# A change to a kernel

A Trainium2 kernel in raw Bass. Each change is traced through the code before it is run; then its result is given, and at the end why.

## The inputs

The reference program's inputs, by name, type and shape:

~~~text
x: float32 [12500, 256]
src: int32 [200000]
dst: int32 [200000]
L0_gnn_W: float32 [256, 512]
L0_gnn_b: float32 [256]
L0_ffn_router_w: float32 [8, 256]
L0_ffn_w1: float32 [8, 256, 256]
L0_ffn_b1: float32 [8, 256]
L0_ffn_w2: float32 [8, 256, 256]
L0_ffn_b2: float32 [8, 256]
~~~

## The kernel

This version passes the check below. Parts that the changes do not touch are left out, as marked.

~~~python
import concourse.bass as bass
from concourse import mybir
from concourse.alu_op_type import AluOpType as ALU
from contextlib import ExitStack
P = 128
N = 12500
D = 256
E = 8
EDGES = 200000
T = (N + P - 1) // P
TAIL = N - (T - 1) * P
NP = T * P
CH = 125
NCH = EDGES // CH
GC = 32
NG = NCH // GC
BITS = 7
EXP0 = 16
POW0 = 4 * 6 + 1
KEPT = 70
LATE = 4
ND = NG // 2
LAG = 2
IB = ND - LAG
PA = ND + 1
KP, KR = 100, 4
H1, H2 = 4, 25
TP = H1 * H2
assert TP >= T
KEY = 16384
B = 7
NB = T // B
G = E * (E - 1) // 2
NT = (N + G * (P - 1)) // P
AHEAD = 4
NW = (NT + AHEAD - 1) // AHEAD
EBITS = 3
ROW = D + 4
PADID = NP - 1
DEPTH = 8
BLK = 9
PAIRS = T // 2
LBANK = [2, 3, 6, 7]
TBANK = [0, 1, 4, 5]
PBANK = [4, 5, 0, 1, 6, 7]
RG = 28
ROUTED = [(n, min(RG, T - n)) for n in range(0, T, RG)]
PIECES = [(n, B) for n in range(0, T - B, B)] + [(91, 4), (95, 3)]
TURNED = [(n, t, min(2, first + more - t)) for n, (first, more) in enumerate(PIECES) for t in range(first, first + more, 2)]
OB = 7
SCALE = 64.0
EPS = 1e-5
def gathered(n):
    return 16 * sum(PIECES[k][1] for k in range(n % 2, n + 1, 2))
def turned(t):
    return sum(at < t for _, at, _ in TURNED)
class Count:
    def __init__(self, eng, sem):
        self.eng, self.sem, self.base, self.n = eng, sem, 0, 0
    def start(self, base):
        self.base, self.n = base, 0
    def done(self, instruction):
        instruction.then_inc(self.sem, 1)
        self.n += 1
    def settle(self):
        self.eng.wait_ge(self.sem, self.base + self.n)
def gnn_moe(nc, x, src_cols, edge_rows, wg, bg, rw, w1, b1, w2, b2, out):
    f32, f16, bf16, i32, u16, u8 = (mybir.dt.float32, mybir.dt.float16, mybir.dt.bfloat16, mybir.dt.int32, mybir.dt.uint16,
                               mybir.dt.uint8)
    ACT = mybir.ActivationFunctionType
    AX = mybir.AxisListType
    ds = bass.ds
    SIZE = {f32: 4, i32: 4, f16: 2, bf16: 2, u16: 2}
    agg_rows = nc.dram_tensor("agg_rows", [NP + P, D], f32).ap()
    tok_rows = nc.dram_tensor("tok_rows", [NP, ROW], f32).ap()
    key_rows = nc.dram_tensor("key_rows", [NCH, 2 * CH], i32).ap()
    ctx = ExitStack()
    with ctx:
        def sb(name, shape, dt):
            return ctx.enter_context(nc.sbuf_tensor(name, shape, dt))
        def sem(name):
            return ctx.enter_context(nc.semaphore(name))
        big = sb("big", [P, T * D * 4], u8)
        w1s = [[sb(f"w1s{w}{c}", [P, E, D], f16) for c in range(2)] for w in range(2)]
        w2s = [[sb(f"w2s{w}{c}", [P, E, D], f16) for c in range(2)] for w in range(2)]
        wgs = sb("wgs", [P, 2, 2, 2 * D], f16)
        rws = sb("rws", [P, 2, E], f32)
        b1s = sb("b1s", [P, E, 2], f32)
# ... lines 89 to 126 left out
        arena_bytes = 70656
        arena = sb("arena", [P, arena_bytes], u8)
        class Arena:
            def __init__(self, base, size):
                self.at, self.base, self.size = 0, base, size
            def take(self, shape, dt):
                n = SIZE[dt]
                for s in shape[1:]:
                    n *= s
                a = self.base[0:shape[0], self.at:self.at + n].bitcast(dt)
                self.at += (n + 31) // 32 * 32
                assert self.at <= self.size, self.at
                names = "abcdef"[:len(shape) - 1]
                if len(names) > 1:
                    a = a.rearrange(f"p ({' '.join(names)}) -> p {' '.join(names)}",
                                    **{k: s for k, s in zip(names, shape[1:])})
                return a
        xs = Arena(big, T * D * 4).take([P, T, D], f32)
        one = Arena(arena, arena_bytes)
        lo7 = one.take([CH, NCH], bf16)
        hi1 = one.take([CH, NCH], bf16)
        hi2 = one.take([CH, NCH], bf16)
        prep = Arena(arena, arena_bytes)
        prep.at = one.at
        src_rows = prep.take([P, NCH], i32)
        srcs = src_rows[0:CH, :]
        part = prep.take([CH, NCH], i32)
        quot = prep.take([CH, NCH], i32)
        oh_lo = one.take([CH, GC, P, 2], bf16)
        oh_hi = one.take([CH, GC, TP, 2], bf16)
        oh_1 = one.take([CH, GC, H1, 2], bf16)
        oh_2 = one.take([CH, GC, H2, 2], bf16)
        weigh = one.take([CH, GC, H1, 2], bf16)
        iota = one.take([P, P, 2], bf16)
        xn = one.take([P, 2, 2, D], f32)
        xh = one.take([P, 2, 2 * D], f16)
        xl = one.take([P, 2, 2 * D], f16)
        pb = one.take([P, 2, 2 * D], f32)
        wst = one.take([P, 2, 2 * D], f32)
        wgf = wst.rearrange("p k d -> p (k d)")
        onesh = one.take([P, P], f16)
        brow = one.take([P, D], f16)
        bpart = xn[0:1, 0, :, :].rearrange("p a d -> p (a d)").bitcast(f16)[:, 0:3 * D].rearrange("p (n d) -> p n d", d=D)
        brest = pb[0:1, 0, 0:D]
        late = Arena(big, T * D * 4)
        late.at = KEPT * D * 4
        vbuf = late.take([P, NG, T], f32)
        two = Arena(arena, arena_bytes)
        t32 = Arena(arena, arena_bytes).take([P, 2, B, D], f32)
        er = two.take([P, 2, B, 2 * CH], i32)
        found = two.take([P, B, CH], f32)
        wm = two.take([P, B], f32)
        wmi = two.take([P, B], i32)
        wabs = two.take([P, B], f32)
        pg = two.take([P, 2, B, D], f32)
# ... lines 182 to 199 left out
        base = three.take([64, T], bf16)
# ... lines 201 to 225 left out
        bank = [ctx.enter_context(nc.psum_tensor(f"bank{i}", [P, 512], f32)) for i in range(8)]
# ... lines 227 to 231 left out
        w_prep = sem("w_prep")
        zeroed, iota_ready, consts_ready = sem("zeroed"), sem("iota_ready"), sem("consts_ready")
        pool_done, vec_done, act_done = sem("pool_done"), sem("vec_done"), sem("act_done")
        self_taken = sem("self_taken")
        std_ready, ln_ready, var_ready = sem("std_ready"), sem("ln_ready"), sem("var_ready")
        onehots_ready, onehots_used = sem("onehots_ready"), sem("onehots_used")
        xn_ready, xt_ready, xh_ready, xl_ready = sem("xn_ready"), sem("xt_ready"), sem("xh_ready"), sem("xl_ready")
        rest_ready, w_high = sem("rest_ready"), sem("w_high")
        g_ready, self_added, agg_copied = sem("g_ready"), sem("self_added"), sem("agg_copied")
        brow_zeroed, bparts_ready, s_brows = sem("brow_zeroed"), sem("bparts_ready"), sem("s_brows")
        agg_stored = [sem("agg_stored0"), sem("agg_stored1")]
        s_brow = sem("s_brow")
        cid_ready, scaled = sem("cid_ready"), sem("scaled")
        quot_ready, hi1_ready, linear_high = sem("quot_ready"), sem("hi1_ready"), sem("linear_high")
        er_full = [sem("er_full0"), sem("er_full1")]
        er_used, gat_ready = sem("er_used"), sem("gat_ready")
        consts3_ready = sem("consts3_ready")
        s_b2, b2_scaled = sem("s_b2"), sem("b2_scaled")
        pg_full = [sem("pg_full0"), sem("pg_full1")]
        pg_used = sem("pg_used")
        t_ready, tt_ready, ttc_ready, lg_ready = sem("t_ready"), sem("tt_ready"), sem("ttc_ready"), sem("lg_ready")
        ttl_ready, rw_ready = sem("ttl_ready"), sem("rw_ready")
        rows_stored = [sem("rows_stored0"), sem("rows_stored1")]
# ... lines 255 to 273 left out
        def key_part(rows, q):
            return rows[q * KP * KR:(q + 1) * KP * KR, :].rearrange("(p r) c -> p (r c)", r=KR)
        def tokens(a, t, n):
            return a[ds(t * P, n * P), :].rearrange("(s p) d -> p s d", p=P)
        def tile(i, u, d):
            return i + (u + d) // DEPTH, (u + d) % DEPTH
        def wait_tile(eng, semaphore, i, u, more):
            count = i * DEPTH + (u + more)
            if not isinstance(count, int) or count > 0:
                eng.wait_ge(semaphore, count)
# ... lines 284 to 303 left out
        def word(eng, k):
            return eng.value_load(tab[0:1, ds(k, 1)])
        def load_experts(eng, known, i, u):
            k = u // AHEAD
            if u % AHEAD == 0 and u < NT:
                known[k] = word(eng, i * (DEPTH // AHEAD) + k)
        def experts_of(known, u):
            codes = known[u // AHEAD] >> (2 * EBITS * (u % AHEAD))
            return [codes & (E - 1), (codes >> EBITS) & (E - 1)]
        @block.sync
        def _(sp):
            def load_x(c):
                sp.dma_start(xs[:, c * x_chunk:(c + 1) * x_chunk, :], tokens(x, c * x_chunk, x_chunk)).then_inc(s_x[c], 16)
            def load_late(c):
                first = KEPT + c * LATE
                n = min(LATE, T - 1 - first)
                sp.dma_start(xs[:, first:first + n, :], tokens(x, first, n)).then_inc(s_late[c], 16)
                if first + n == T - 1:
                    sp.dma_start(xs[0:TAIL, T - 1, :], x[(T - 1) * P:N, :]).then_inc(s_late[c], 16)
            sp.dma_start(src_rows, src_cols).then_inc(s_src, 16)
            sp.wait_ge(s_src, 16)
            sp.dma_start(bgs[:, :], bg.rearrange("(a d) -> a d", a=1).broadcast_to([P, D])).then_inc(s_small, 16)
            load_x(0)
            sp.dma_start(wgf, wg).then_inc(s_wg, 16)
# ... lines 328 to 340 left out
            def load_weight(w, e, k):
                sp.dma_start(wst[:, k, :].rearrange("p (c f) -> p c f", c=2),
                             w[ds(e, 1), :, :].rearrange("e (c k) f -> k (e c) f", k=P)).then_inc(s_wst[k], 16)
            def store_agg(i, k):
                sp.wait_ge(agg_copied, i + 1)
                sp.dma_start(agg_rows[ds(2 * i * P, 2 * P), :].rearrange("(k p) d -> p k d", p=P),
                             pb[:, k, :].rearrange("p (k d) -> p k d", k=2)).then_inc(agg_stored[k], 16)
            def store_and_load(i, k, w, e):
                store_agg(i, k)
                sp.wait_ge(w_prep, i - IB)
                load_weight(w, e, k)
# ... lines 352 to 376 left out
            sp.dma_start(b2t.rearrange("p e d -> p (e d)"),
                         b2.rearrange("(a e) d -> a (e d)", a=1).broadcast_to([P, E * D])).then_inc(s_b2, 16)
            for n, (first, more) in enumerate(PIECES):
                sp.wait_ge(t_ready, first + more)
                sp.dma_start(tok_rows[first * P:(first + more) * P, 0:D].rearrange("(s p) d -> p s d", p=P),
                             t32[:, n % 2, 0:more, :]).then_inc(rows_stored[n % 2], 16)
            sp.wait_ge(meta_ready, 1)
            sp.dma_start(tok_rows[:, D:ROW].rearrange("(t p) m -> p t m", p=P), meta[:, :, :]).then_inc(meta_stored, 16)
            for k in range(DEPTH):
                sp.wait_ge(out_stored[k], 16 * len(range(k, NT, DEPTH)))
        @block.gpsimd
        def _(pool):
            did = Count(pool, pool_done)
            gp = nc.gpsimd
            gp.iota(iota, [[1, P], [0, 2]], 0, 0, allow_small_or_imprecise_dtypes=True).then_inc(iota_ready, 1)
            gp.memset(brow, 0.0).then_inc(brow_zeroed, 1)
            for j in range(GC):
                gp.memset(weigh.rearrange("p (g c) h q -> p g c h q", g=2)[:, :, j // 2, :, j % 2],
                          2.0 ** (BITS * j + EXP0 - 127)).then_inc(iota_ready, 1)
            gp.memset(onesh, 1.0).then_inc(consts_ready, 1)
            did.done(gp.iota(pow2[:, :].bitcast(f32), [[4, NG]], POW0, 0, allow_small_or_imprecise_dtypes=True))
            gp.memset(eps[:, :], EPS).then_inc(iota_ready, 1)
            did.done(gp.memset(minus1[:, :], -1.0))
            gp.iota(nid[:, :], [[P, T]], 0, 1, allow_small_or_imprecise_dtypes=True).then_inc(consts_ready, 1)
            did.done(gp.memset(ident[:, :], 0.0))
            did.done(gp.memset(identh[:, :], 0.0))
            did.done(gp.memset(nidenth[:, :], 0.0))
            did.done(gp.memset(idents[:, :], 0.0))
            did.settle()
            gp.tensor_scalar(pow2[:, :], pow2[:, :].bitcast(f32), float(1 << 23), None, ALU.mult).then_inc(consts_ready, 1)
            for m, v in ((ident, 1.0), (identh, 1.0), (nidenth, -1.0), (idents, SCALE)):
                gp.affine_select(out=m[:, :], in_=m[:, :], compare_op=ALU.not_equal, fill=v, base=0,
                                 pattern=[[-1, P]], channel_multiplier=1).then_inc(consts_ready, 1)
            gp.iota(kcode, [[KEY, CH]], KEY, 0).then_inc(consts3_ready, 1)
            def early_norm(p, k):
                of = ds(2 * p, 2)
# ... lines 413 to 421 left out
                did.settle()
                gp.tensor_tensor(nmr[:, of], negm[:, k, :], rstd[:, of], ALU.mult).then_inc(ln_ready, 1)
            did.done(gp.memset(tri, 1.0))
            gp.memset(ones, 1.0).then_inc(consts3_ready, 1)
            did.done(gp.memset(qr[:, :], 1.0))
            did.settle()
            gp.memset(qr[0:32, :], float(P)).then_inc(consts3_ready, 1)
            gp.iota(iota2[:, :, :], [[1, P], [0, 2]], 0, 0, allow_small_or_imprecise_dtypes=True).then_inc(consts3_ready, 1)
            gp.iota(tval[:, :], [[1, T]], 0, 0, allow_small_or_imprecise_dtypes=True).then_inc(consts3_ready, 1)
            did.done(gp.memset(identg[:, :, :], 0.0))
            gp.iota(jrow[:, :], [[1, NT]], 0, 0, allow_small_or_imprecise_dtypes=True).then_inc(consts3_ready, 1)
            gp.iota(pone[:, :], [[1, 1]], 1, 1, allow_small_or_imprecise_dtypes=True).then_inc(consts3_ready, 1)
            did.done(gp.memset(steps[:, 0:1], 0.0))
            did.done(gp.memset(steps[:, 1:2], 1.0))
            gp.iota(rank, [[-1, E]], E, 0, allow_small_or_imprecise_dtypes=True).then_inc(consts3_ready, 1)
            did.settle()
            gp.affine_select(out=tri, in_=tri, compare_op=ALU.is_gt, fill=0.0, base=0,
                             pattern=[[1, P]], channel_multiplier=-1).then_inc(consts3_ready, 1)
            early_norm(0, 0)
            pool.wait_ge(linear_high, 2)
            pool.wait_ge(s_small, 48)
            did.done(gp.tensor_scalar(brest, bgs[0:1, 0:D], SCALE, None, ALU.mult))
# ... lines 444 to 489 left out
            for n, (first, more) in enumerate(PIECES):
                pool.wait_ge(gat_ready, (first + more - 1) // B + 1)
                if n >= 2:
                    pool.wait_ge(pg_used, n - 1)
# ... lines 494 to 497 left out
            def gather_tile(j):
                gp.indirect_dma_start(xg[:, j % DEPTH, :], None, tok_rows,
                                      bass.IndirectOffsetOnAxis(gidx[:, j:j + 1], 0)).then_inc(xg_full[j % DEPTH], 16)
# ... lines 501 to 513 left out
        def _(act):
            sc = nc.scalar
            def take_groups(d):
                act.wait_ge(onehots_used, 2 * d + 2)
                sums = bank[4][:, 0:2 * TP].bitcast(u16).rearrange("p (g t h) -> p g t h", g=2, h=2)
                for h in range(2):
                    g = 2 * d + h
                    last = sc.activation(vbuf[:, ds(g, 1), :].rearrange("p a t -> p (a t)"), sums[:, h, 0:T, 1], ACT.Copy,
                                         scale=pow2[:, ds(g, 1)].bitcast(f32))
                last.then_inc(scaled, 1)
# ... lines 524 to 526 left out
            def row(t):
                return xs[:, ds(t, 1), :].rearrange("p a d -> p (a d)")
            def sums(p, k):
                for h in range(2):
                    last = sc.activation(junk[h], row(2 * p + h), ACT.Identity, accum_out=sumb[:, k, h:h + 1])
                return last
            def means(k):
                adid.done(sc.activation(negm[:, k, :], sumb[:, k, :], ACT.Copy, scale=-1.0 / D))
            def squares(p, k):
                for h in range(2):
                    last = sc.activation(junk[2 + h], row(2 * p + h), ACT.Square, bias=negm[:, k, h:h + 1],
                                         accum_out=sqb[:, k, h:h + 1])
                return last
            def root(k):
                sc.activation(stdb[:, k, :], sqb[:, k, :], ACT.Sqrt, bias=eps[:, :], scale=1.0 / D).then_inc(std_ready, 1)
            def deviation(p, k):
                act.wait_ge(var_ready, p - PA + 1)
                sc.activation(stdb[:, k, :], mvb[:, k, :, 1], ACT.Sqrt, bias=eps[:, :]).then_inc(std_ready, 1)
            def take_self(i, k):
                sc.activation(xs[:, ds(2 * i, 2), :].rearrange("p a d -> p (a d)"), bank[2 + k][:, :], ACT.Copy,
                              scale=1.0 / SCALE).then_inc(self_taken, 1)
            def normalise(i, k):
                for h in range(2):
                    t = 2 * i + h
                    sc.activation(xn[:, k, h, :], xs[:, ds(t, 1), :].rearrange("p a d -> p (a d)"), ACT.Identity,
                                  bias=nmr[:, ds(t, 1)], scale=rstd[:, ds(t, 1)]).then_inc(xn_ready, 1)
            def take_high(i, k, first):
                act.wait_ge(xt_ready, i + 1)
                if not first:
                    act.wait_ge(g_ready, i - 1)
                sc.activation(xh[:, k, :], bank[k][:, :], ACT.Copy).then_inc(xh_ready, 1)
            def take_low(i, k, first):
                act.wait_ge(rest_ready, i + 1)
                if not first:
                    act.wait_ge(g_ready, i - 1)
                sc.activation(xl[:, k, :], bank[7][:, :], ACT.Copy).then_inc(xl_ready, 1)
            def take_products(i, k, first):
                act.wait_ge(g_ready, i + 1)
                if not first:
                    act.wait_ge(agg_stored[k], 8 * (i - k))
                sc.activation(pb[:, k, :], bank[5 + k][:, :], ACT.Copy, scale=1.0 / SCALE).then_inc(agg_copied, 1)
            def high_weight(m, k, ws, e):
                act.wait_ge(s_wst[k], 8 * (m - k) + 16)
                for c in range(2):
                    last = sc.activation(ws[0][c][:, ds(e, 1), :].rearrange("p e f -> p (e f)"),
                                         wst[:, k, c * D:(c + 1) * D], ACT.Copy, scale=SCALE)
                last.then_inc(w_high, 1)
            def act_pair(d, k, groups=True, ws=None, e=None):
                known = isinstance(d, int)
                i = d - LAG
                ahead = groups and (not known or d + 2 < PA)
                if ahead:
                    adid.start(before_pairs + 3 * d)
                    adid.done(sums(d + 2, k))
                if not groups and (not known or d + 1 < T // 2):
                    deviation(d + 1, 1 - k)
                if groups:
                    take_groups(d)
                if not known or 0 <= i + 1 < T // 2:
                    take_high(i + 1, 1 - k, known and i + 1 < 2)
                if ahead:
                    adid.settle()
                if not known or d < T // 2:
                    act.wait_ge(ln_ready, d + 1)
                if ahead:
                    means(k)
                    adid.settle()
                if known and d == 0:
                    act.wait_ge(s_brows, 48)
                if not known or d < T // 2:
                    normalise(d, k)
                if ahead:
                    adid.done(squares(d + 2, k))
                    adid.settle()
                    root(k)
                if not known or i >= 0:
                    take_products(i, k, known and i < 2)
                if groups and (not known or i >= 0):
                    take_self(i, k)
                if groups and (not known or i + 1 >= 0):
                    take_low(i + 1, 1 - k, known and i + 1 < 2)
                if ws is not None:
                    high_weight(d - ND, 1 - k, ws, e)
            act.wait_ge(quot_ready, 1)
            sc.activation(hi1, quot, ACT.Copy).then_inc(hi1_ready, 1)
            act.wait_ge(iota_ready, 2 + GC)
            act.wait_ge(s_x[0], 16)
            adid.done(sums(0, 0))
            adid.settle()
            means(0)
            adid.done(sums(1, 1))
            adid.settle()
            means(1)
            adid.settle()
            adid.done(squares(0, 0))
# ... lines 622 to 627 left out
            act.wait_ge(s_small, 48)
            sc.activation(bpart[:, 0, :], bgs[0:1, 0:D], ACT.Copy, scale=SCALE).then_inc(linear_high, 1)
            act.wait_ge(s_wg, 16)
            sc.activation(wgs[:, 0, :, :].rearrange("p a b -> p (a b)"), wgf, ACT.Copy, scale=SCALE).then_inc(linear_high, 1)
            act.wait_ge(consts_ready, 7)
            for d in range(4):
                act_pair(d, d % 2)
            for c in range(1, 2 * PA // x_chunk + 1):
                act.wait_ge(s_x[c], 16)
            with act.Fori(2, ND // 2) as j:
                for k in range(2):
                    act_pair(2 * j + k, k)
            act_pair(ND - 1, (ND - 1) % 2)
            for m in range(E):
                act_pair(ND + m, (ND + m) % 2, groups=False, ws=w1s, e=m)
            act.wait_ge(s_keys, 64)
            for m in range(E, 2 * E):
                act_pair(ND + m, (ND + m) % 2, groups=False, ws=w2s, e=m - E)
            for d in range(ND + 2 * E, T // 2 + LAG):
                act_pair(d, d % 2, groups=False)
            def copy_transposed(m):
                _, t, n = TURNED[m]
                act.wait_ge(tt_ready, t + n)
                if m >= 4:
                    act.wait_ge(lg_ready, m - 3)
                sc.activation(tTh[:, m % 4, 0:n * D], bank[TBANK[m % 4]][:, 0:n * D], ACT.Copy).then_inc(ttc_ready, 1)
            m = 0
            for n, (first, more) in enumerate(PIECES):
                if n == 2:
                    act.wait_ge(s_b2, 16)
                    flat = b2t.rearrange("p e d -> p (e d)")
                    sc.activation(flat, flat, ACT.Copy, scale=SCALE).then_inc(b2_scaled, 1)
                act.wait_ge(var_ready, T // 2 - PA + n + 1)
                sc.activation(std[:, first:first + more], mv[:, first:first + more, 1], ACT.Sqrt,
# ... lines 662 to 676 left out
            act.wait_ge(m2_ready, 1)
            sc.activation(e2v, m2, ACT.Exp, scale=1.0 / SCALE).then_inc(lexp_ready, 1)
            for k in range(PAIRS // OB):
                act.wait_ge(onhi_ready, k + 1)
# ... lines 681 to 687 left out
            def high_tokens(i, u):
                wait_tile(act, xd_ready, i, u, 1)
                wait_tile(act, h_ready, i, u, -3)
                sc.activation(xth[:, u % 4, :], bank[u % 2][:, 0:2 * P], ACT.Copy).then_inc(xth_ready, 1)
            def high_hidden(i, u):
                wait_tile(act, gelu_ready, i, u, 1)
                wait_tile(act, y_ready, i, u, -3)
                sc.activation(hh[:, u % 4, :], h32[:, u % 2, :], ACT.Copy).then_inc(hh_ready, 1)
            def gelu(i, u, e):
                wait_tile(act, h_ready, i, u, 1)
                wait_tile(act, hl_ready, i, u, -1)
                for x in range(2):
                    for f in range(2):
                        at = (2 * x + f) * P
                        last = sc.activation(h32[:, u % 2, at:at + P], bank[2 + u % 2][:, at:at + P], ACT.Gelu,
                                             bias=b1s[:, ds(e[x], 1), f], scale=1.0 / SCALE)
                last.then_inc(gelu_ready, 1)
            def first_bias(i, u, e):
                if not isinstance(i, int) or i > 0:
                    act.wait_ge(out_stored[u], 16 * i)
                sc.activation(ob[:, u, :], b2t[:, ds(e[0], 1), :].rearrange("p a d -> p (a d)"), ACT.Identity,
                              bias=xg[:, u, D + 1:D + 2], scale=xg[:, u, D + 2:D + 3]).then_inc(bias_ready, 1)
            def act_step(i, u, j, known):
                if j is None or 0 <= j - 1 < NT:
                    high_hidden(*tile(i, u, -1))
                if j is None or j + 2 < NT:
                    high_tokens(*tile(i, u, 2))
                if j is None or 0 <= j < NT:
                    e = experts_of(known, u if j is None else j)
                    first_bias(i, u, e)
                    gelu(i, u, e)
            schedule(act, act_step)
        @block.tensor
        def _(pe):
            mm = nc.tensor.matmul
            pe.wait_ge(consts_ready, 7)
            def groups_of_chunks(d):
                pe.wait_ge(onehots_ready, d + 1)
                if not isinstance(d, int) or d > 0:
                    pe.wait_ge(scaled, d)
                for h in range(2):
                    for c in range(GC):
                        at = (h * GC + c) // 2
                        last = mm(bank[4][:, h * TP:(h + 1) * TP], oh_lo[:, at, :, c % 2], oh_hi[:, at, :, c % 2],
                                  start=(c == 0), stop=(c == GC - 1))
                    last.then_inc(onehots_used, 1)
            def node_linear(i, k, first, early):
                pe.wait_ge(xl_ready, i + 1)
                if not first:
                    if early:
                        pe.wait_ge(self_taken, i - 1)
                    elif i >= IB + 2:
                        pe.wait_ge(self_added, i - IB - 1)
                    else:
                        pe.wait_ge(self_taken, i - 1)
                    pe.wait_ge(agg_copied, i - 1)
                for h in range(2):
                    mm(bank[5 + k][:, h * D:(h + 1) * D], onesh, brow, start=True, stop=False)
                    if early:
                        mm(bank[2 + k][:, h * D:(h + 1) * D], idents[:, :],
                           xs[:, ds(2 * i + h, 1), :].rearrange("p a d -> p (a d)"), start=True, stop=False)
                    n = 0
                    for c in range(2):
                        for a, w in ((xh, 0), (xh, 1), (xl, 0)):
                            for to, half in ((bank[2 + k], 0), (bank[5 + k], 1)):
                                last = mm(to[:, h * D:(h + 1) * D], a[:, k, h * D + c * P:h * D + (c + 1) * P],
                                          wgs[:, w, c, half * D:(half + 1) * D],
                                          start=(not early and half == 0 and n == 0), stop=(n == 5))
                            n += 1
                last.then_inc(g_ready, 1)
            def node_transposes(i, k, first):
                pe.wait_ge(xn_ready, 2 * i + 2)
                if not first:
                    pe.wait_ge(xl_ready, i - 1)
                for h in range(2):
                    for c in range(2):
                        last = mm(bank[k][:, h * D + c * P:h * D + (c + 1) * P], xn[:, k, h, c * P:(c + 1) * P],
                                  ident[:, :], start=True, stop=True)
                last.then_inc(xt_ready, 1)
            def node_rest(i, k, first=False):
                if not first:
                    pe.wait_ge(xl_ready, i)
                for h in range(2):
                    for c in range(2):
                        mm(bank[7][:, h * D + c * P:h * D + (c + 1) * P], xn[:, k, h, c * P:(c + 1) * P],
                           ident[:, :], start=(h == 0 and c == 0), stop=False)
                pe.wait_ge(xh_ready, i + 1)
                mm(bank[7][:, :], nidenth[:, :], xh[:, k, :], start=False, stop=True).then_inc(rest_ready, 1)
            def pe_pair(d, k, groups=True):
                known = isinstance(d, int)
                i = d - LAG
# ... lines 779 to 840 left out
            def count(n):
                pe.wait_ge(hot_ready, n + 1)
                first, more = ROUTED[n]
                for t in range(first, first + more):
                    last = mm(bank[2][0:G, t:t + 1], hot[:, t // 2, :, t % 2], ones[:, 0:1], start=True, stop=True)
                return last
            def places_in(n, lhs, what, k):
                first, end = blocks[n]
                return mm(bank[PBANK[n]][:, 0:(end - first) * 2 * G], lhs,
                          what[:, first:end, :, :].rearrange("p t g q -> p (t g q)"), start=(k == 0), stop=(k == 1))
# ... lines 851 to 857 left out
            pe.wait_ge(nt_ready, 1)
            mm(bank[2][0:G, 100:101], tri[0:G, 0:G], ntb[:, 0:1], start=True, stop=True).then_inc(start_ready, 1)
            pe.wait_ge(spread_ready, 1)
            for n in range(6):
# ... lines 862 to 877 left out
            def tile_in(i, u):
                wait_tile(pe, xtl_ready, i, u, -1)
                pe.wait_ge(xg_full[u], 16 * i + 16)
                for c in range(2):
                    last = nc.tensor.transpose(bank[u % 2][:, c * P:(c + 1) * P], xg[:, u, c * P:(c + 1) * P], ident[:, :])
                last.then_inc(xd_ready, 1)
# ... lines 884 to 893 left out
            def second_layer(e):
                parts = {}
                for x in range(2):
                    for w in range(2):
                        for c in range(2):
                            parts[x, w, c] = w2s[w][c][:, ds(e[x], 1), :].rearrange("p a d -> p (a d)")
                            pe.lower_ap(parts[x, w, c])
                return parts
# ... lines 902 to 914 left out
            def tile_out(i, u, parts):
                wait_tile(pe, hl_ready, i, u, 1)
                wait_tile(pe, o_ready, i, u, -1)
                for x in range(2):
                    to = bank[4 + u % 2][:, x * D:(x + 1) * D]
                    n = 0
                    for c in range(2):
                        for a, w in ((hh, 0), (hl, 0), (hh, 1)):
                            at = (2 * x + c) * P
                            last = mm(to, a[:, u % 4, at:at + P], parts[x, w, c], start=(n == 0), stop=(n == 5))
                            n += 1
                last.then_inc(y_ready, 1)
            def pe_step(i, u, j, known):
                if j is None or j + 2 < NT:
                    tile_in(*tile(i, u, 2))
                if j is None or 0 <= j < NT:
                    tile_hidden(i, u, first_layer(experts_of(known, u if j is None else j)))
                if j is None or 0 <= j - 2 < NT:
                    tile_out(*tile(i, u, -2), second_layer(experts_of(known, (u if j is None else j) - 2)))
            schedule(pe, pe_step)
        @block.vector
        def _(dve):
            ve = nc.vector
            did = Count(dve, vec_done)
            def step(instruction):
                did.done(instruction)
                did.settle()
            dve.wait_ge(s_src, 16)
            step(ve.tensor_scalar(part, srcs, 7, None, ALU.logical_shift_right))
            ve.tensor_scalar(quot, part, 1.0 / H2, -0.48, ALU.mult, ALU.add).then_inc(quot_ready, 1)
            did.done(ve.scalar_tensor_tensor(lo7, part, -float(P), srcs, ALU.mult, ALU.add))
            dve.wait_ge(quot_ready, 1)
            did.done(ve.scalar_tensor_tensor(hi2, quot, -float(H2), part, ALU.mult, ALU.add))
            def statistics(p, k):
                for h in range(2):
                    last = ve.bn_stats(bst3[:, 2 * k + h, :], xs[:, ds(2 * p + h, 1), :].rearrange("p a d -> p (a d)"))
                did.done(last)
            def variance(k):
                for h in range(2):
                    last = ve.bn_aggr(mvb[:, k, h, :], bst3[:, 2 * k + h, :])
                last.then_inc(var_ready, 1)
            def layer_norm(p, k):
                of = ds(2 * p, 2)
                dve.wait_ge(std_ready, p + 1)
                step(ve.reciprocal(rstd[:, of], stdb[:, k, :]))
                ve.scalar_tensor_tensor(nmr[:, of], mvb[:, k, :, 0], -1.0, rstd[:, of], ALU.mult, ALU.mult
                                        ).then_inc(ln_ready, 1)
            def pairs(table, d):
                return table[:, ds(2 * d * GC, 2 * GC)].rearrange("p (c q) -> p c q", q=2).unsqueeze(2)
            def low_onehots(d, h):
                of = slice(h * GC // 2, (h + 1) * GC // 2)
                ve.tensor_tensor(oh_lo[:, of, :, :], iota[0:CH, :, :].unsqueeze(1).broadcast_to([CH, GC // 2, P, 2]),
                                 lo7[:, ds((2 * d + h) * GC, GC)].rearrange("p (c q) -> p c q", q=2).unsqueeze(2)
                                 .broadcast_to([CH, GC // 2, P, 2]), ALU.is_equal)
            def first_high(d):
                did.done(ve.tensor_tensor(oh_1, iota[0:CH, 0:H1, :].unsqueeze(1).broadcast_to([CH, GC, H1, 2]),
                                          pairs(hi1, d).broadcast_to([CH, GC, H1, 2]), ALU.is_equal))
            def second_high(d):
                ve.tensor_tensor(oh_2, iota[0:CH, 0:H2, :].unsqueeze(1).broadcast_to([CH, GC, H2, 2]),
                                 pairs(hi2, d).broadcast_to([CH, GC, H2, 2]), ALU.is_equal)
            def weigh_high():
                did.done(ve.tensor_tensor(oh_1, oh_1, weigh, ALU.mult))
            def high_products():
                for a in range(H1):
                    last = ve.tensor_tensor(oh_hi[:, :, a * H2:(a + 1) * H2, :], oh_2,
                                            oh_1[:, :, a:a + 1, :].broadcast_to([CH, GC, H2, 2]), ALU.mult)
                last.then_inc(onehots_ready, 1)
            def add_self(i, k):
                dve.wait_ge(g_ready, i + 1)
                xp = xs[:, ds(2 * i, 2), :].rearrange("p a d -> p (a d)")
                ve.scalar_tensor_tensor(xp, bank[2 + k][:, :], 1.0 / SCALE, xp, ALU.mult, ALU.add
                                        ).then_inc(self_added, 1)
            def low_pair(i, k):
                dve.wait_ge(xh_ready, i + 1)
                dve.wait_ge(g_ready, i - 1)
                ve.tensor_tensor(xl[:, k, :], bank[k][:, :], xh[:, k, :], ALU.subtract).then_inc(xl_ready, 1)
            def low_weight(m, k, ws, e):
                dve.wait_ge(w_high, m + 1)
                for c in range(2):
                    high, low = (ws[n][c][:, ds(e, 1), :].rearrange("p e f -> p (e f)") for n in range(2))
                    last = ve.scalar_tensor_tensor(low, wst[:, k, c * D:(c + 1) * D], SCALE, high, ALU.mult, ALU.subtract)
                last.then_inc(w_prep, 1)
            latest = latest_found[:, :]
            def edge_step(d, k, base):
                known = isinstance(d, int)
                more = not known or d < ND - 1
                did.start(base)
                high_products()
                if more:
                    dve.wait_ge(onehots_ready, d + 1)
                    first_high(d + 1)
                    second_high(d + 1)
                if more:
                    did.settle()
                    weigh_high()
                    for h in range(2):
                        dve.wait_ge(onehots_used, 2 * d + 1 + h)
                        low_onehots(d + 1, h)
                    did.settle()
                else:
                    dve.wait_ge(scaled, ND - 1)
                    left = NG - 2
                    while left % 2 == 0:
                        left //= 2
                        step(ve.tensor_tensor(vbuf[:, 0:left, :], vbuf[:, 0:left, :], vbuf[:, left:2 * left, :], ALU.max))
                    step(ve.tensor_tensor(latest, vbuf[:, 0, :], vbuf[:, 1, :], ALU.max))
                    for g in range(2, left):
                        step(ve.tensor_tensor(latest, latest, vbuf[:, g, :], ALU.max))
            dve.wait_ge(iota_ready, 2 + GC)
            did.settle()
            second_high(0)
            dve.wait_ge(hi1_ready, 1)
            first_high(0)
            did.settle()
            weigh_high()
            for h in range(2):
                low_onehots(0, h)
            did.settle()
            per = 2
            for d in range(4):
                edge_step(d, d % 2, did.base + did.n)
            before = did.base + did.n - 4 * per
            with dve.Fori(2, ND // 2) as j:
                for k in range(2):
                    edge_step(2 * j + k, k, before + per * (2 * j + k))
            edge_step(ND - 1, (ND - 1) % 2, before + per * (ND - 1))
            for c in range(len(s_x)):
                dve.wait_ge(s_x[c], 16)
            def node_step(d):
# ... lines 1044 to 1046 left out
                if d + 1 < T // 2:
                    statistics(d + 1, (d + 1) % 2)
                    did.settle()
                    variance((d + 1) % 2)
                if ND - 1 <= d - LAG < T // 2:
                    low_pair(d - LAG, d % 2)
                if d - LAG - 1 >= IB:
# ... lines 1054 to 1060 left out
            dve.wait_ge(consts3_ready, 10)
            dve.wait_ge(scaled, ND)
            did.settle()
            for g in (NG - 2, NG - 1):
# ... lines 1065 to 1078 left out
            for b in range(NB):
# ... lines 1080 to 1093 left out
                step(ve.tensor_scalar(wmi, wmi, KEY - 1, None, ALU.bitwise_and))
                ve.tensor_tensor(gat[:, of], wmi, wabs, ALU.add).then_inc(gat_ready, 1)
                for d in steps_left[2 * b + 3:2 * b + 4]:
                    node_step(d)
            def route(c):
# ... lines 1099 to 1101 left out
                def wide(a):
                    return a[:, of].unsqueeze(2).broadcast_to([P, n, E])
# ... lines 1104 to 1126 left out
                ve.tensor_tensor(hot[:, pairs_of, :, :], iota2[:, 1:G + 1, :].unsqueeze(1).broadcast_to([P, n // 2, G, 2]),
                                 pidp[:, of].rearrange("p (t q) -> p t q", q=2).unsqueeze(2).broadcast_to([P, n // 2, G, 2]),
                                 ALU.is_equal).then_inc(hot_ready, 1)
            def low_turned(upto):
                while low_turned.done < upto:
# ... lines 1132 to 1229 left out
            def two(row, k):
                return row[:, 2 * OB * k:2 * OB * (k + 1)].rearrange("p (t q) -> p t q", q=2).unsqueeze(2)
# ... lines 1232 to 1255 left out
            def low_tokens(i, u):
                wait_tile(dve, xth_ready, i, u, 1)
                wait_tile(dve, h_ready, i, u, -3)
                ve.tensor_tensor(xtl[:, u % 4, :], bank[u % 2][:, 0:2 * P], xth[:, u % 4, :], ALU.subtract
                                 ).then_inc(xtl_ready, 1)
            def low_hidden(i, u):
                wait_tile(dve, hh_ready, i, u, 1)
                wait_tile(dve, y_ready, i, u, -3)
                ve.tensor_tensor(hl[:, u % 4, :], h32[:, u % 2, :], hh[:, u % 4, :], ALU.subtract).then_inc(hl_ready, 1)
            def second_bias(i, u, e):
                wait_tile(dve, bias_ready, i, u, 1)
                ve.scalar_tensor_tensor(ob[:, u, :], b2t[:, ds(e[1], 1), :].rearrange("p a d -> p (a d)"),
                                        xg[:, u, D + 3:D + 4], ob[:, u, :], ALU.mult, ALU.add).then_inc(biases_ready, 1)
            def residual(i, u):
                wait_tile(dve, biases_ready, i, u, 1)
                ve.scalar_tensor_tensor(ob[:, u, :], xg[:, u, 0:D], xg[:, u, D:D + 1], ob[:, u, :], ALU.mult, ALU.add
                                        ).then_inc(res_ready, 1)
            def first_expert(i, u):
                wait_tile(dve, y_ready, i, u, 1)
                wait_tile(dve, res_ready, i, u, 1)
                ve.scalar_tensor_tensor(ob[:, u, :], bank[4 + u % 2][:, 0:D], xg[:, u, D + 2:D + 3], ob[:, u, :],
                                        ALU.mult, ALU.add).then_inc(oa_ready, 1)
            def second_expert(i, u):
                wait_tile(dve, oa_ready, i, u, 1)
                ve.scalar_tensor_tensor(ob[:, u, :], bank[4 + u % 2][:, D:2 * D], xg[:, u, D + 3:D + 4], ob[:, u, :],
                                        ALU.mult, ALU.add).then_inc(o_ready, 1)
# ... lines 1282 to 1298 left out
def kernel(x, src, dst, L0_gnn_W, L0_gnn_b, L0_ffn_router_w, L0_ffn_w1, L0_ffn_b1, L0_ffn_w2, L0_ffn_b2):
# ... lines 1300 to 1319 left out
    args = [nc.dram_tensor(k, v.shape, mb.dt.from_np(v.dtype), kind="ExternalInput").ap() for k, v in arrays.items()]
    out = nc.dram_tensor("out", (N, D), mb.dt.float32, kind="ExternalOutput").ap()
# ... lines 1322 to 1324 left out
~~~

## The check

Each version is built for the chip and then run in the instruction-level simulator with its race detector on. The run must end, and the outputs must be finite and agree with the reference within bounds. A version can fail by a data race, a semaphore race, a deadlock, NaN or inf, wrong values, a read of memory that it has not written, or a refusal by the build. The simulator fills memory that was never written with NaN and refuses most reads of bytes that still belong to an earlier tile.

## Change 1, to the kernel above

~~~diff
--- before.py
+++ after.py
@@ -23,6 +23,8 @@
 LAG = 2
 IB = ND - LAG
 PA = ND + 1
+WD = 8
+ONE8 = 0x38
 KP, KR = 100, 4
 H1, H2 = 4, 25
 TP = H1 * H2
@@ -65,8 +67,8 @@
     def settle(self):
         self.eng.wait_ge(self.sem, self.base + self.n)
 def gnn_moe(nc, x, src_cols, edge_rows, wg, bg, rw, w1, b1, w2, b2, out):
-    f32, f16, bf16, i32, u16, u8 = (mybir.dt.float32, mybir.dt.float16, mybir.dt.bfloat16, mybir.dt.int32, mybir.dt.uint16,
-                               mybir.dt.uint8)
+    f32, f16, bf16, i32, u16, u8, f8 = (mybir.dt.float32, mybir.dt.float16, mybir.dt.bfloat16, mybir.dt.int32, mybir.dt.uint16,
+                               mybir.dt.uint8, mybir.dt.float8e4)
     ACT = mybir.ActivationFunctionType
     AX = mybir.AxisListType
     ds = bass.ds
@@ -143,21 +145,29 @@
                 return a
         xs = Arena(big, T * D * 4).take([P, T, D], f32)
         one = Arena(arena, arena_bytes)
-        lo7 = one.take([CH, NCH], bf16)
-        hi1 = one.take([CH, NCH], bf16)
-        hi2 = one.take([CH, NCH], bf16)
+        block_of = one.take([CH, NCH], u16)
+        word_of = one.take([CH, NCH], u16)
+        byte_of = one.take([CH, NCH], u16)
+        hi1 = one.take([CH, NCH], u16)
+        hi2 = one.take([CH, NCH], u16)
         prep = Arena(arena, arena_bytes)
         prep.at = one.at
         src_rows = prep.take([P, NCH], i32)
-        srcs = src_rows[0:CH, :]
-        part = prep.take([CH, NCH], i32)
-        quot = prep.take([CH, NCH], i32)
-        oh_lo = one.take([CH, GC, P, 2], bf16)
+        srcs = src_rows[0:CH, :].bitcast(u16).rearrange("p (n q) -> p n q", q=2)[:, :, 0]
+        node = prep.take([CH, NCH], u16)
+        part = prep.take([CH, NCH], u16)
+        odd = prep.take([CH, NCH], u16)
+        oh_lo = one.take([CH, 2 * GC, WD, WD], u16)
+        oh_lo8 = oh_lo.rearrange("p c a w -> p (c a w)").bitcast(f8).rearrange("p (c n) -> p c n", n=P)
+        oh_word = one.take([CH, 2 * GC, WD], bf16)
+        oh_block = one.take([CH, 2 * GC, WD, 2], bf16)
         oh_hi = one.take([CH, GC, TP, 2], bf16)
         oh_1 = one.take([CH, GC, H1, 2], bf16)
         oh_2 = one.take([CH, GC, H2, 2], bf16)
         weigh = one.take([CH, GC, H1, 2], bf16)
         iota = one.take([P, P, 2], bf16)
+        digit = one.take([CH, 2, 3, 2 * GC, 2], u16)
+        iota8 = one.take([P, WD], bf16)
         xn = one.take([P, 2, 2, D], f32)
         xh = one.take([P, 2, 2 * D], f16)
         xl = one.take([P, 2, 2 * D], f16)
@@ -242,7 +252,8 @@
         agg_stored = [sem("agg_stored0"), sem("agg_stored1")]
         s_brow = sem("s_brow")
         cid_ready, scaled = sem("cid_ready"), sem("scaled")
-        quot_ready, hi1_ready, linear_high = sem("quot_ready"), sem("hi1_ready"), sem("linear_high")
+        tables_ready, linear_high = sem("tables_ready"), sem("linear_high")
+        groups_begun, digits_ready, digits_used = sem("groups_begun"), sem("digits_ready"), sem("digits_used")
         er_full = [sem("er_full0"), sem("er_full1")]
         er_used, gat_ready = sem("er_used"), sem("gat_ready")
         consts3_ready = sem("consts3_ready")
@@ -389,6 +400,7 @@
             did = Count(pool, pool_done)
             gp = nc.gpsimd
             gp.iota(iota, [[1, P], [0, 2]], 0, 0, allow_small_or_imprecise_dtypes=True).then_inc(iota_ready, 1)
+            gp.iota(iota8, [[1, WD]], 0, 0, allow_small_or_imprecise_dtypes=True).then_inc(iota_ready, 1)
             gp.memset(brow, 0.0).then_inc(brow_zeroed, 1)
             for j in range(GC):
                 gp.memset(weigh.rearrange("p (g c) h q -> p g c h q", g=2)[:, :, j // 2, :, j % 2],
@@ -571,6 +583,13 @@
                     last = sc.activation(ws[0][c][:, ds(e, 1), :].rearrange("p e f -> p (e f)"),
                                          wst[:, k, c * D:(c + 1) * D], ACT.Copy, scale=SCALE)
                 last.then_inc(w_high, 1)
+            def take_digits(d, k):
+                if not isinstance(d, int) or d >= 2:
+                    act.wait_ge(digits_used, d - 1)
+                for n, table in enumerate((word_of, byte_of, block_of)):
+                    last = sc.activation(digit[:, k, n, :, :], table[:, ds(2 * GC * d, 2 * GC)].unsqueeze(2)
+                                         .broadcast_to([CH, 2 * GC, 2]), ACT.Copy)
+                last.then_inc(digits_ready, 1)
             def act_pair(d, k, groups=True, ws=None, e=None):
                 known = isinstance(d, int)
                 i = d - LAG
@@ -580,6 +599,8 @@
                     adid.done(sums(d + 2, k))
                 if not groups and (not known or d + 1 < T // 2):
                     deviation(d + 1, 1 - k)
+                if groups and (not known or d + 2 < ND):
+                    take_digits(d + 2, k)
                 if groups:
                     take_groups(d)
                 if not known or 0 <= i + 1 < T // 2:
@@ -607,9 +628,10 @@
                     take_low(i + 1, 1 - k, known and i + 1 < 2)
                 if ws is not None:
                     high_weight(d - ND, 1 - k, ws, e)
-            act.wait_ge(quot_ready, 1)
-            sc.activation(hi1, quot, ACT.Copy).then_inc(hi1_ready, 1)
-            act.wait_ge(iota_ready, 2 + GC)
+            act.wait_ge(tables_ready, 1)
+            for d in range(2):
+                take_digits(d, d)
+            act.wait_ge(iota_ready, 3 + GC)
             act.wait_ge(s_x[0], 16)
             adid.done(sums(0, 0))
             adid.settle()
@@ -634,10 +656,11 @@
                 act_pair(d, d % 2)
             for c in range(1, 2 * PA // x_chunk + 1):
                 act.wait_ge(s_x[c], 16)
-            with act.Fori(2, ND // 2) as j:
+            with act.Fori(2, ND // 2 - 1) as j:
                 for k in range(2):
                     act_pair(2 * j + k, k)
-            act_pair(ND - 1, (ND - 1) % 2)
+            for d in range(ND - 3, ND):
+                act_pair(d, d % 2)
             for m in range(E):
                 act_pair(ND + m, (ND + m) % 2, groups=False, ws=w1s, e=m)
             act.wait_ge(s_keys, 64)
@@ -725,10 +748,11 @@
                 pe.wait_ge(onehots_ready, d + 1)
                 if not isinstance(d, int) or d > 0:
                     pe.wait_ge(scaled, d)
+                pe.sem_inc(groups_begun, 1)
                 for h in range(2):
                     for c in range(GC):
-                        at = (h * GC + c) // 2
-                        last = mm(bank[4][:, h * TP:(h + 1) * TP], oh_lo[:, at, :, c % 2], oh_hi[:, at, :, c % 2],
+                        at = h * GC + c
+                        last = mm(bank[4][:, h * TP:(h + 1) * TP], oh_lo8[:, at, :], oh_hi[:, at // 2, :, c % 2],
                                   start=(c == 0), stop=(c == GC - 1))
                     last.then_inc(onehots_used, 1)
             def node_linear(i, k, first, early):
@@ -940,11 +964,16 @@
                 did.done(instruction)
                 did.settle()
             dve.wait_ge(s_src, 16)
-            step(ve.tensor_scalar(part, srcs, 7, None, ALU.logical_shift_right))
-            ve.tensor_scalar(quot, part, 1.0 / H2, -0.48, ALU.mult, ALU.add).then_inc(quot_ready, 1)
-            did.done(ve.scalar_tensor_tensor(lo7, part, -float(P), srcs, ALU.mult, ALU.add))
-            dve.wait_ge(quot_ready, 1)
-            did.done(ve.scalar_tensor_tensor(hi2, quot, -float(H2), part, ALU.mult, ALU.add))
+            step(ve.tensor_copy(node, srcs))
+            ve.tensor_scalar(word_of, node, 1, WD - 1, ALU.logical_shift_right, ALU.bitwise_and)
+            did.done(ve.tensor_scalar(odd, node, 1, None, ALU.bitwise_and))
+            did.done(ve.tensor_scalar(part, node, BITS, None, ALU.logical_shift_right))
+            ve.tensor_scalar(block_of, node, 4, WD - 1, ALU.logical_shift_right, ALU.bitwise_and)
+            dve.wait_ge(vec_done, did.n - 1)
+            ve.tensor_scalar(byte_of, odd, float(255 * ONE8), float(ONE8), ALU.mult, ALU.add).then_inc(tables_ready, 1)
+            did.settle()
+            step(ve.tensor_scalar(hi1, part, 1.0 / H2, -0.48, ALU.mult, ALU.add))
+            did.done(ve.scalar_tensor_tensor(hi2, hi1, -float(H2), part, ALU.mult, ALU.add))
             def statistics(p, k):
                 for h in range(2):
                     last = ve.bn_stats(bst3[:, 2 * k + h, :], xs[:, ds(2 * p + h, 1), :].rearrange("p a d -> p (a d)"))
@@ -961,11 +990,24 @@
                                         ).then_inc(ln_ready, 1)
             def pairs(table, d):
                 return table[:, ds(2 * d * GC, 2 * GC)].rearrange("p (c q) -> p c q", q=2).unsqueeze(2)
-            def low_onehots(d, h):
-                of = slice(h * GC // 2, (h + 1) * GC // 2)
-                ve.tensor_tensor(oh_lo[:, of, :, :], iota[0:CH, :, :].unsqueeze(1).broadcast_to([CH, GC // 2, P, 2]),
-                                 lo7[:, ds((2 * d + h) * GC, GC)].rearrange("p (c q) -> p c q", q=2).unsqueeze(2)
-                                 .broadcast_to([CH, GC // 2, P, 2]), ALU.is_equal)
+            def digit_of(k, n):
+                return digit[:, k, n, :, :].unsqueeze(2).broadcast_to([CH, 2 * GC, WD // 2, 2])
+            words_split = oh_word.rearrange("p c (w q) -> p c w q", q=2)
+            def eq_words(d, k):
+                dve.wait_ge(digits_ready, d + 1)
+                did.done(ve.tensor_tensor(words_split, iota8[0:CH, :].rearrange("p (w q) -> p w q", q=2).unsqueeze(1)
+                                          .broadcast_to([CH, 2 * GC, WD // 2, 2]), digit_of(k, 0), ALU.is_equal))
+            def eq_blocks(k):
+                ve.tensor_tensor(oh_block, iota[0:CH, 0:WD, :].unsqueeze(1).broadcast_to([CH, 2 * GC, WD, 2]),
+                                 digit[:, k, 2, :, :].unsqueeze(2).broadcast_to([CH, 2 * GC, WD, 2]), ALU.is_equal)
+            def word_bytes(k):
+                ve.tensor_tensor(words_split, words_split, digit_of(k, 1), ALU.mult).then_inc(digits_used, 1)
+            def low_onehots(h):
+                of = slice(h * GC, (h + 1) * GC)
+                shape = [CH, GC, WD, WD // 2, 2]
+                return ve.tensor_tensor(oh_lo[:, of, :, :].rearrange("p c a (w q) -> p c a w q", q=2),
+                                        words_split[:, of, :, :].unsqueeze(2).broadcast_to(shape),
+                                        oh_block[:, of, :, :].unsqueeze(3).broadcast_to(shape), ALU.mult)
             def first_high(d):
                 did.done(ve.tensor_tensor(oh_1, iota[0:CH, 0:H1, :].unsqueeze(1).broadcast_to([CH, GC, H1, 2]),
                                           pairs(hi1, d).broadcast_to([CH, GC, H1, 2]), ALU.is_equal))
@@ -1001,16 +1043,22 @@
                 did.start(base)
                 high_products()
                 if more:
+                    did.settle()
+                    eq_words(d + 1, 1 - k)
+                    eq_blocks(1 - k)
                     dve.wait_ge(onehots_ready, d + 1)
                     first_high(d + 1)
+                    dve.wait_ge(vec_done, base + 1)
+                    word_bytes(1 - k)
                     second_high(d + 1)
-                if more:
                     did.settle()
                     weigh_high()
-                    for h in range(2):
-                        dve.wait_ge(onehots_used, 2 * d + 1 + h)
-                        low_onehots(d + 1, h)
-                    did.settle()
+                    dve.wait_ge(digits_used, d + 2)
+                    dve.wait_ge(onehots_used, 2 * d + 1)
+                    low_onehots(0)
+                    dve.wait_ge(onehots_used, 2 * d + 2)
+                    dve.wait_ge(vec_done, base + 3)
+                    did.done(low_onehots(1))
                 else:
                     dve.wait_ge(scaled, ND - 1)
                     left = NG - 2
@@ -1020,17 +1068,19 @@
                     step(ve.tensor_tensor(latest, vbuf[:, 0, :], vbuf[:, 1, :], ALU.max))
                     for g in range(2, left):
                         step(ve.tensor_tensor(latest, latest, vbuf[:, g, :], ALU.max))
-            dve.wait_ge(iota_ready, 2 + GC)
+            dve.wait_ge(iota_ready, 3 + GC)
+            first_high(0)
             did.settle()
             second_high(0)
-            dve.wait_ge(hi1_ready, 1)
-            first_high(0)
-            did.settle()
             weigh_high()
-            for h in range(2):
-                low_onehots(0, h)
-            did.settle()
-            per = 2
+            eq_words(0, 0)
+            eq_blocks(0)
+            did.settle()
+            word_bytes(0)
+            dve.wait_ge(digits_used, 1)
+            low_onehots(0)
+            did.done(low_onehots(1))
+            per = 4
             for d in range(4):
                 edge_step(d, d % 2, did.base + did.n)
             before = did.base + did.n - 4 * per
~~~

### Trace

1. Hunks in order.
- Constants WD=8, ONE8=0x38; dtype `f8`.
- Arena `one`: u16 tables `block_of, word_of, byte_of, hi1, hi2`; `prep` gets `src_rows, node, part, odd`; `oh_lo` becomes u16 [CH,64,8,8] with fp8 view `oh_lo8`; new `oh_word, oh_block, digit, iota8`.
- Semaphores: `quot_ready, hi1_ready` leave; `tables_ready, groups_begun, digits_ready, digits_used` come.
- Pool: one more iota, counted on `iota_ready`.
- ACT: `take_digits`, its calls, the `iota_ready` wait, `Fori(2, ND//2 - 1)` plus three peeled pairs.
- PE: `pe.sem_inc(groups_begun, 1)`; stationary operand from `oh_lo8`.
- DVE: table prologue, one-hot functions, `edge_step`, first-step prologue, `per = 4`.

2. Space. NCH=1600, NG=50, ND=25. Five tables take 16000 bytes. `oh_lo` is 16000–24192, `oh_word` to 25216, `oh_block` to 27264, `oh_hi` to 40064, `oh_1` to 40576, `oh_2` to 43776, `weigh` to 44288, `iota` to 44800, `digit` to 46336, `iota8` to 46368. Then xn 50464, xh 52512, xl 54560, pb 58656, wst 62752, onesh 63008, brow 63520. The limit is 70656. The former end was 60672, so growth is 2848 bytes. Takes that may follow `one.at` are in left-out lines.

3. Overlay of `prep`: src_rows 16000–22400, node to 25600, part to 28800, odd to 32000. It overlaps oh_lo, oh_word, oh_block and the front of oh_hi. Does anything early write there? Pool writes weigh, iota, iota8, brow and onesh, all from 43776 up; ACT writes `digit` at 44800. The first overlay writer is DVE `eq_words(0, 0)`, after a `did.settle()` that covers hi2, the last reader of `part`. Node and odd were read earlier still. This closes.

4. Table values. `srcs` is the low half of each i32, and 12500 fits in 16 bits. word=(node>>1)&7, block=(node>>4)&7, part=node>>7. byte = odd*14280+56, which gives 56 (0x0038) or 14336 (0x3800), both exact in fp32 and bf16. For part=0, hi1 is -0.48 stored to u16; the former code relied on rounding as well (part=25 gives 0.52 and must give 1), so -0.48 rounds to zero. Counts: node copy 1, odd 2, part 3; `dve.wait_ge(vec_done, did.n - 1)` waits for 2, odd. The following settle gets part; hi1 is 4 and settled, hi2 is 5.

5. Does `tables_ready` cover word_of and block_of, which increment nothing? They stand ahead of byte_of on the VectorE queue, which the Trainium skill's PSUM page calls strict FIFO. The increment fires at byte_of's completion, and the code's existing `last.then_inc` pattern rests on the same order within VectorE. ACT then reads written data.

6. Layout. `low_onehots` writes word[c][w]*block[c][a] at u16 index 8a+w, so byte 16a+2w+odd holds 0x38, and that is node&127. As e4m3, 0x38 has exponent field 7, so it is 1.0; zero bytes are 0. PE uses `at = h*GC+c` for oh_lo8 and `at // 2, c % 2` for oh_hi; GC is even, so c%2 equals at%2 and both name one chunk. 125 partitions agree on both sides.

7. Operand forms. Is a five-dim `shape` legal for tensor_tensor? The Trainium skill's DVE operand page describes `s3s3d3_tt` as three 3-D patterns. words_split: (w q) is contiguous, leaving c, a(step 0), wq: three. oh_block: c steps 16 = 8*2, so c and a fold, leaving ca, w(step 0), q: three. The output folds to one. It fits if the build folds dims, which the printed lines do not show. Mixed fp8 stationary and bf16 moving operands: the Trainium skill does not say that this is refused. bf16 beside u16 inputs is numeric in mult and is_equal. Both SBUF inputs of each new op start in quadrant 0.

8. `iota_ready`: iota 1, iota8 1, weigh 32, eps 1, which is 35. Both printed waits ask for 3+GC = 35, so each waits for the full count.

9. DVE first-step prologue. first_high(0) is 6; settle covers hi2 and oh_1. second_high(0), weigh_high 7, eq_words(0,0) 8 after digits_ready 1, eq_blocks, settle 8. word_bytes(0) raises digits_used to 1; the wait for 1 covers it and the earlier eq_blocks. low_onehots(1) is 9. Nothing settles 9 before high_products, but that op does not read oh_lo; PE waits for its `onehots_ready`, which is raised after low_onehots in the same queue.

10. edge_step(0), base 9: settle 9, eq_words 10 (digits_ready 2), eq_blocks, onehots_ready 1, first_high 11, wait base+1=10, word_bytes gives digits_used 2, second_high, settle 11, weigh_high 12, wait digits_used 2, onehots_used 1, low_onehots(0), onehots_used 2, wait base+3=12, low_onehots(1) 13. Four increments match `per = 4`. The next high_products reads oh_1 and oh_2 finished by 12, and overwrites oh_hi only after onehots_used 2.

11. Middle and last: after four steps the count is 25, before=9. d=10 starts at 49. d=24 has base 105 = 9+24*4 and no `more` branch; its vector maxima go on from 106. The former settle after low_onehots waited for weigh_high, which the wait for base+3 now does; the next step's settle at base+0 covers low_onehots(1) ahead of the oh_word overwrite.

12. `digit` slots. take_digits(d) waits digits_used >= d-1, which word_bytes(d-2) raises; eq_words and eq_blocks of that slot are earlier on DVE. For d=2 it needs 1. Parity: act_pair passes k for d+2, edge_step 1-k for d+1, both the parity of their index.

13. ACT coverage: 0 and 1 early; known d=0..3 give 2..5; the loop j=2..10 is d=4..21, giving 6..23; peeled 22 gives 24; 23 and 24 give none. All 25 are made, matching eq_words up to index 24. `ahead` for d=22,23 stays true (24, 25 < 26) and is false for 24, as before the peeling.

14. Can ACT and DVE block each other? act_pair(d) waits digits_used d+1, from word_bytes(d) in edge_step(d-1). By then take_groups(d-1) has seen onehots_used 2d, so PE finished groups d-1, edge_step(d-2) can end and edge_step(d-1) needs only digits_ready d+1, raised two pairs earlier. For d=0 word_bytes(0) needs only the prologue digits. No cycle. `pe_pair` is partly left out, but groups(d) gains no wait.

15. `groups_begun` is incremented and no printed line waits for it, so no wait can be met wrongly. It follows the waits on the PE and frees nothing.

16. Later phase: er, found and pg overlap the tables, which ACT now reads too. The loads' waits are left out. ACT's last table read finishes before eq_words(24), and that before high_products(24), so anything ordered after the last `onehots_ready` is ordered after it.

17. Weighing: values, counts, slot reuse and liveness all close. The riskiest new access is PE reading `oh_lo8` with no settle after low_onehots(1); `last.then_inc(onehots_ready, 1)` behind it closes it. What remains is builder acceptance of the five-dim operands and mixed matmul dtypes, and hidden arena takes. A pass is forecast.

Verdict before the run: it passes the check (chance of passing: 77 in 100).

### Result

The version passed the check. It also gave the right result on a Trainium2 chip.

## Why change 1 passed

A near version failed with a data race:

~~~text
RaceCondition: Single-core race (core 0)
WRITE(arena) without proper synchronization with prior op WRITE(arena) which is Pool instruction #7, but this WRITE is only synchronized with Pool instructions through #4.
Prior Instruction I-254 :  PL Iota out=[dt.bfloat16@arena_set+14400:[[35328, 128], [1, 8]]] pattern=[[1, 8]] base=0 channel_multiplier=0  update:S[iota_ready]++1
[cut]
~~~

From that version to this one:

~~~diff
--- before.py
+++ after.py
@@ -162,6 +162,4 @@
         oh_word = one.take([CH, 2 * GC, WD], bf16)
         oh_block = one.take([CH, 2 * GC, WD, 2], bf16)
-        digit = one.take([CH, 2, 3, 2 * GC, 2], u16)
-        iota8 = one.take([P, WD], bf16)
         oh_hi = one.take([CH, GC, TP, 2], bf16)
         oh_1 = one.take([CH, GC, H1, 2], bf16)
@@ -169,4 +167,6 @@
         weigh = one.take([CH, GC, H1, 2], bf16)
         iota = one.take([P, P, 2], bf16)
+        digit = one.take([CH, 2, 3, 2 * GC, 2], u16)
+        iota8 = one.take([P, WD], bf16)
         xn = one.take([P, 2, 2, D], f32)
         xh = one.take([P, 2, 2 * D], f16)
~~~

The easiest place to break is the overlay. `prep.at = one.at` puts `src_rows`, `node`, `part` and `odd` on bytes 16000 to 32000, over later `one` buffers. Pool writes `iota8` early, and VectorE's table lines wait only for `s_src` and their own counts; `dve.wait_ge(iota_ready, 3 + GC)` comes after them.

Here `digit` and `iota8` are taken after `iota`, at 44800 and 46336, clear of the overlay. In the near version they stood before `oh_hi`, giving `digit` 27264 to 28800 and `iota8` from 28800. The message's Pool Iota writes bf16 offset 14400, byte 28800, which is where `odd` begins. The unnamed second write is likely the `ve.tensor_scalar(odd, ...)`, which no wait orders with that Iota. The rule comes from the message: a write needs synchronisation with the earlier Pool write, and this one reached only Pool instruction #4. The move of the two takes is the whole difference.

By the printed lines the near `digit` also covered `part`. ACT could write it after `tables_ready`, while the `hi1` and `hi2` lines still read `part`. That second race is not in the message. No chip run of the near version is shown. In the passing version the same placement removes both overlaps.

The trace in hindsight. The forecast was right. Step 3 decided it: it lists the overlay as 16000 to 32000, puts Pool's early writes "all from 43776 up" and ACT's `digit` at 44800, which is exactly what the near version lacked. One clause is false: step 16 says that `pg` overlaps the tables, but by the printed takes `er`, `found`, `wm`, `wmi` and `wabs` put `pg` at byte 17632, past the tables' end at 16000; only `er` and `found` of the three overlap them, and the forecast does not rest on `pg`. Step 7 left a guess about folding five-dim operands and the mixed matmul dtypes; the pass shows that the build took them. Steps 2 and 16 rested on left-out arena takes and load waits, and the passing run met no fault there. The last step named the PE read of `oh_lo8` as riskiest, though the near run broke at the placement that step 3 had closed.

To carry over. When new buffers join an arena whose later part doubles as scratch, work out their byte ranges against the scratch, and for each early writer on another engine find the wait that orders it with the scratch writes and reads.
